# A change to a kernel

A Trainium2 kernel in Tile. Each change is traced through the code before it is run; then its result is given, and at the end why.

## The reference

~~~python
import numpy as np
import jax
import jax.numpy as jnp
def _softmax(x, axis=-1):
    return jax.nn.softmax(x, axis=axis)
def _gelu(x):
    return jax.nn.gelu(x, approximate=True)
def _silu(x):
    return jax.nn.silu(x)
def _sigmoid(x):
    return jax.nn.sigmoid(x)
def _layernorm(x, axis=-1, eps=1e-5):
    m = jnp.mean(x, axis=axis, keepdims=True)
    v = jnp.var(x, axis=axis, keepdims=True)
    return (x - m) / jnp.sqrt(v + eps)
def _scatter_add(tgt, idx, src, axis=0):
    return tgt.at[idx].add(src)
def _segment_sum(src, seg, n):
    return jax.ops.segment_sum(src, seg, n)
kernel_name = 'mk_conv_seq_d2_conv_nchw512_da11cf'
def setup_inputs(seed: int = 0):
    np.random.seed(seed)
    _w = jnp.asarray
    def _rec_inputs():
        import jax
        import jax.numpy as jnp
        _gk = jax.random.key(seed)
        x = -0.0002928 + 1 * jax.random.normal(jax.random.fold_in(_gk, 1), (8, 512, 32, 32), jnp.float32)
        return x
    x = _rec_inputs()
    def _L0_conv_setup():
        import jax, jax.numpy as jnp
        import numpy as np
        import math
        C = 512
        NUM_HEADS = 8
        HEAD_DIM = C // NUM_HEADS
        GROUPS = 8
        EPS = 1e-05
        key = jax.random.key(seed)
        ks = jax.random.split(key, 7)
        B, H, W = (8, 32, 32)
        x = jax.random.normal(ks[0], (B, C, H, W), dtype=jnp.float32)
        gn_scale = jax.random.normal(ks[1], (C,), dtype=jnp.float32) * 0.02 + 1.0
        gn_bias = jax.random.normal(ks[2], (C,), dtype=jnp.float32) * 0.02
        qkv_w = jax.random.normal(ks[3], (3 * C, C), dtype=jnp.float32) / math.sqrt(C)
        qkv_b = jax.random.normal(ks[4], (3 * C,), dtype=jnp.float32) * 0.02
        proj_w = jax.random.normal(ks[5], (C, C), dtype=jnp.float32) / math.sqrt(C)
        proj_b = jax.random.normal(ks[6], (C,), dtype=jnp.float32) * 0.02
        return {'x': x, 'gn_scale': gn_scale, 'gn_bias': gn_bias, 'qkv_w': qkv_w, 'qkv_b': qkv_b, 'proj_w': proj_w, 'proj_b': proj_b}
    _L0_conv_all = _L0_conv_setup()
    _L0_conv_in = {k: v for k, v in _L0_conv_all.items() if k in ('gn_scale', 'gn_bias', 'qkv_w', 'qkv_b', 'proj_w', 'proj_b', )}
    del _L0_conv_all
    def _L1_conv_setup():
        import jax, jax.numpy as jnp
        import numpy as np
        NUM_HEADS = 8
        NUM_GROUPS = 32
        EPS = 1e-05
        key = jax.random.key(seed)
        ks = jax.random.split(key, 7)
        B, C, H, W = (8, 512, 32, 32)
        x = jax.random.normal(ks[0], (B, C, H, W), dtype=jnp.float32)
        gn_w = jnp.ones((C,), dtype=jnp.float32)
        gn_b = jnp.zeros((C,), dtype=jnp.float32)
        qkv_w = jax.random.normal(ks[1], (3 * C, C), dtype=jnp.float32) * (1.0 / np.sqrt(C))
        qkv_b = jnp.zeros((3 * C,), dtype=jnp.float32)
        proj_w = jax.random.normal(ks[2], (C, C), dtype=jnp.float32) * (1.0 / np.sqrt(C))
        proj_b = jnp.zeros((C,), dtype=jnp.float32)
        return {'x': x, 'gn_w': gn_w, 'gn_b': gn_b, 'qkv_w': qkv_w, 'qkv_b': qkv_b, 'proj_w': proj_w, 'proj_b': proj_b}
    _L1_conv_all = _L1_conv_setup()
    _L1_conv_in = {k: v for k, v in _L1_conv_all.items() if k in ('gn_w', 'gn_b', 'qkv_w', 'qkv_b', 'proj_w', 'proj_b', )}
    del _L1_conv_all
    return {
        "x": x,
        "L0_conv_gn_scale": _L0_conv_in["gn_scale"],
        "L0_conv_gn_bias": _L0_conv_in["gn_bias"],
        "L0_conv_qkv_w": _L0_conv_in["qkv_w"],
        "L0_conv_qkv_b": _L0_conv_in["qkv_b"],
        "L0_conv_proj_w": _L0_conv_in["proj_w"],
        "L0_conv_proj_b": _L0_conv_in["proj_b"],
        "L1_conv_gn_w": _L1_conv_in["gn_w"],
        "L1_conv_gn_b": _L1_conv_in["gn_b"],
        "L1_conv_qkv_w": _L1_conv_in["qkv_w"],
        "L1_conv_qkv_b": _L1_conv_in["qkv_b"],
        "L1_conv_proj_w": _L1_conv_in["proj_w"],
        "L1_conv_proj_b": _L1_conv_in["proj_b"],
    }
def reference(x, L0_conv_gn_scale, L0_conv_gn_bias, L0_conv_qkv_w, L0_conv_qkv_b, L0_conv_proj_w, L0_conv_proj_b, L1_conv_gn_w, L1_conv_gn_b, L1_conv_qkv_w, L1_conv_qkv_b, L1_conv_proj_w, L1_conv_proj_b):
    import jax
    import jax.numpy as jnp
    def _L0_conv_ref(x, gn_scale, gn_bias, qkv_w, qkv_b, proj_w, proj_b):
        import jax, jax.numpy as jnp
        import numpy as np
        import math
        C = 512
        NUM_HEADS = 8
        HEAD_DIM = C // NUM_HEADS
        GROUPS = 8
        EPS = 1e-05
        B, C_, H, W = x.shape
        N = H * W
        residual = x
        xg = x.reshape(B, GROUPS, C_ // GROUPS * H * W)
        mean = xg.mean(axis=-1, keepdims=True)
        var = xg.var(axis=-1, keepdims=True)
        xn = ((xg - mean) * jax.lax.rsqrt(var + EPS)).reshape(B, C_, H, W)
        xn = xn * gn_scale[None, :, None, None] + gn_bias[None, :, None, None]
        xt = xn.reshape(B, C_, N)
        qkv = jnp.einsum('oc,bcn->bon', qkv_w, xt) + qkv_b[None, :, None]
        q, k, v = jnp.split(qkv, 3, axis=1)
        q = q.reshape(B, NUM_HEADS, HEAD_DIM, N)
        k = k.reshape(B, NUM_HEADS, HEAD_DIM, N)
        v = v.reshape(B, NUM_HEADS, HEAD_DIM, N)
        scale = 1.0 / math.sqrt(HEAD_DIM)
        attn = jnp.einsum('bhdi,bhdj->bhij', q, k) * scale
        attn = jax.nn.softmax(attn, axis=-1)
        out = jnp.einsum('bhij,bhdj->bhdi', attn, v)
        out = out.reshape(B, C_, N)
        out = jnp.einsum('oc,bcn->bon', proj_w, out) + proj_b[None, :, None]
        return out.reshape(B, C_, H, W) + residual
    def _L1_conv_ref(x, gn_w, gn_b, qkv_w, qkv_b, proj_w, proj_b):
        import jax, jax.numpy as jnp
        import numpy as np
        NUM_HEADS = 8
        NUM_GROUPS = 32
        EPS = 1e-05
        B, C, H, W = x.shape
        G = NUM_GROUPS
        hd = C // NUM_HEADS
        scale = hd ** (-0.5)
        xg = x.reshape(B, G, C // G, H, W)
        mean = xg.mean(axis=(2, 3, 4), keepdims=True)
        var = xg.var(axis=(2, 3, 4), keepdims=True)
        xn = ((xg - mean) * jax.lax.rsqrt(var + EPS)).reshape(B, C, H, W)
        xn = xn * gn_w[None, :, None, None] + gn_b[None, :, None, None]
        qkv = jnp.einsum('bchw,oc->bohw', xn, qkv_w) + qkv_b[None, :, None, None]
        qkv = qkv.reshape(B, 3, NUM_HEADS, hd, H * W).transpose(1, 0, 2, 4, 3)
        q, k, v = (qkv[0], qkv[1], qkv[2])
        attn = jax.nn.softmax(jnp.einsum('bhqd,bhkd->bhqk', q, k) * scale, axis=-1)
        out = jnp.einsum('bhqk,bhkd->bhqd', attn, v)
        out = out.transpose(0, 1, 3, 2).reshape(B, C, H, W)
        out = jnp.einsum('bchw,oc->bohw', out, proj_w) + proj_b[None, :, None, None]
        return out + x
    def _gn(v, G=32, eps=1e-5):
        B_, C_, H_, W_ = v.shape
        g = v.reshape(B_, G, C_ // G, H_, W_)
        m = jnp.mean(g, axis=(2, 3, 4), keepdims=True)
        s = jnp.var(g, axis=(2, 3, 4), keepdims=True)
        return ((g - m) / jnp.sqrt(s + eps)).reshape(v.shape)
    def _ln_c(v, eps=1e-6):
        m = jnp.mean(v, axis=1, keepdims=True)
        s = jnp.var(v, axis=1, keepdims=True)
        return (v - m) / jnp.sqrt(s + eps)
    def _ln_t(v, eps=1e-5):
        m = jnp.mean(v, axis=-1, keepdims=True)
        s = jnp.var(v, axis=-1, keepdims=True)
        return (v - m) / jnp.sqrt(s + eps)
    def _to_tokens(v):
        B_, C_, H_, W_ = v.shape
        return v.reshape(B_, C_, H_ * W_).transpose(0, 2, 1)
    def _from_tokens(t, like):
        B_, C_, H_, W_ = like.shape
        return t.transpose(0, 2, 1).reshape(B_, C_, H_, W_)
    x = _L0_conv_ref(x, L0_conv_gn_scale, L0_conv_gn_bias, L0_conv_qkv_w, L0_conv_qkv_b, L0_conv_proj_w, L0_conv_proj_b)
    x = _L1_conv_ref(x, L1_conv_gn_w, L1_conv_gn_b, L1_conv_qkv_w, L1_conv_qkv_b, L1_conv_proj_w, L1_conv_proj_b)
    return x
~~~

## The kernel

This version passes the check below. Parts that the changes do not touch are left out, as marked.

~~~python
import math
from collections import deque
from contextlib import ExitStack
from functools import partial
import concourse.bass as bass
import concourse.tile as tile
from concourse import mybir
from concourse.bass import ts
from concourse.masks import make_identity
F32 = mybir.dt.float32
I32 = mybir.dt.int32
AF = mybir.ActivationFunctionType
ALU = mybir.AluOpType
AX = mybir.AxisListType
DEP = mybir.DependencyInfo(mybir.DependencyClass.Sync, mybir.DependencyReason.DATA)
P = 128
HEADS = 8
EPS = 1e-5
GROUPS = (8, 32)
GAMMA, BETA, QB, KB, VB, PB = range(6)
SUM_MIN, SUM_MAX = 2.0**-20, 2.0**60
def name_of(i):
    return getattr(i, "ins", i).name
def fast_path(ctx, tc, x, qkv_wT, proj_wT, vecs, groups, out, flag):
    nc = tc.nc
    B, C, N = x.shape
    CC = C // P
    D = C // HEADS
    NT = N // P
    FD = 512
    NH = N // FD
    H = P // 2
    FD2 = FD // 2
    BL = 32
    SCALE = 1.0 / math.sqrt(D)
    INNER = (2, 3, 4)
    assert D == H and C == FD
    def pool(name, bufs, **kw):
        return ctx.enter_context(tc.tile_pool(name=name, bufs=bufs, **kw))
# ... lines 40 to 45 left out
    ppool = pool("ppool", 4)
    accpool = pool("accpool", 2)
    tpool = pool("tpool", 1)
    tmppool = pool("tmppool", 2)
    trpool = pool("trpool", 2)
    rbpool = pool("rbpool", 1)
    small = pool("small", 2)
    ps = pool("ps", 1, space=bass.MemoryType.PSUM)
    dram = pool("dram", 2, space=bass.MemoryType.DRAM)
    mids = pool("mids", 1, space=bass.MemoryType.DRAM)
    sbank = [ps.tile([P, 2, FD], F32, tag=f"s{i}", name=f"s{i}") for i in range(2)]
    apair = [ps.tile([P, 2, FD], F32, tag=f"a{i}", name=f"a{i}") for i in range(2)]
    abank = [apair[i // 2][:, i % 2, :] for i in range(4)]
    turns = [t[:, i, :] for i in range(2) for t in (*sbank, *apair)]
    vec = const.tile([P, 2, 6, CC], F32, name="vec")
    gmat = const.tile([P, 2, P], F32, name="gmat")
    ones = const.tile([P, H], F32, name="ones")
    half = const.tile([P, CC], F32, name="half")
    okay = const.tile([P, 2 * BL], F32, name="okay")
    asum = const.tile([P, 2 * B * CC], F32, name="asum")
    inner_left = [
        mids.tile([P, 2, len(INNER), 3, P], F32, tag=f"il{l}", name=f"il{l}") for l in range(2)
    ]
    mid = [mids.tile([C, N], F32, tag=f"mid{b}", name=f"mid{b}") for b in range(B)]
    units = [(l, b) for l in range(2) for b in range(B)]
    def gate(*insts):
        n = nc.tensor.nop(nofuse=True)
        n = getattr(n, "ins", n)
        for i in insts:
            tc.add_manual_dep(n, name_of(i), DEP, reason="tiles of the PE run independently")
    def load_x(u, tiles):
        l, b = units[u]
        src = x[b] if l == 0 else mid[b]
        for c in range(CC):
            nc.sync.dma_start(tiles[c], src[c * P : (c + 1) * P, :])
    def load_xn(u):
        t = xnpool.tile([P, CC, N], F32, tag="xn", name=f"xn_{u}")
        load_x(u, [t[:, c, :] for c in range(CC)])
        return t
    def load_res(u):
        tiles = [ppool.tile([P, N], F32, tag="p", name=f"x_{u}_{c}") for c in range(CC)]
        load_x(u, tiles)
        return tiles
    def load_weights(l):
        mats = []
        src = qkv_wT[l].rearrange("(c p) o -> p c o", p=P)
        for i in range(3):
            a = wpool.tile([P, CC, C], F32, tag=f"w{i}", name=f"w{i}_{l}")
            nc.sync.dma_start(a, src[:, :, i * C : (i + 1) * C])
            mats.append(a)
        return mats
    def mix_weights(l, mats, engine, first=0):
        lefts, parts = [], []
        add, sub = engine.tensor_add, engine.tensor_sub
        for i, a in enumerate(mats, first):
            a11, a12 = a[:, :2, :FD2], a[:, 2:, :FD2]
            a21, a22 = a[:, :2, FD2:], a[:, 2:, FD2:]
            s1, s2, s4 = (
                wpool.tile([P, 2, FD2], F32, tag=f"s{k}w{i}", name=f"s{k}w{i}_{l}")
                for k in (1, 2, 4)
            )
            parts += [
                partial(add, s1, a21, a22), partial(sub, s2, s1, a11),
                partial(sub, a21, a11, a21), partial(sub, s4, a12, s2),
            ]
            lefts.append({1: a11, 2: a12, 3: s4, 4: a22, 5: s1, 6: s2, 7: a21})
        return lefts, parts
    def mix_right(name, low, high):
        b11, b12 = low[:, :, :FD], low[:, :, FD:]
        b21, b22 = high[:, :, :FD], high[:, :, FD:]
        t1, t2, t4 = (
            tpool.tile([P, 2, FD], F32, tag=f"{name[0]}{k}", name=f"{name}_t{k}")
            for k in (1, 2, 4)
        )
        sub = nc.vector.tensor_sub
        parts = (
            partial(sub, t1, b12, b11), partial(sub, t2, b22, t1),
            partial(sub, t4, b21, t2), partial(sub, b12, b22, b12),
        )
        return {1: b11, 2: b21, 3: b22, 4: t4, 5: t1, 6: t2, 7: b12}, parts
    def mix_inner(u, right):
        gp = nc.gpsimd
        factors, parts = {}, []
        for k in INNER:
            b = right[k]
            b11, b12 = b[:, 0, :FD2], b[:, 0, FD2:]
            b21, b22 = b[:, 1, :FD2], b[:, 1, FD2:]
            t = ppool.tile([P, 4, FD2], F32, tag="p", name=f"r{k}_{u}")
            t1, t2, t3, t4 = (t[:, i, :] for i in range(4))
            parts += [
                partial(gp.tensor_sub, t1, b12, b11), partial(gp.tensor_sub, t2, b22, t1),
                partial(gp.tensor_sub, t3, b22, b12), partial(gp.tensor_sub, t4, b21, t2),
            ]
            factors[k] = {1: b11, 2: b21, 3: b22, 4: t4, 5: t1, 6: t2, 7: t3}
        return factors, parts
    def inner_lefts(k, left, made):
        a11, a12 = left[:, 0, :P], left[:, 1, :P]
        a21, a22 = left[:, 0, P:], left[:, 1, P:]
        s1, s2, s4 = (made[:, i, :] for i in range(3))
        return {1: a11, 2: a12, 3: s4, 4: a22, 5: s1, 6: s2, 7: a21}
    def mix_inner_left(l, lefts):
        add, sub = nc.gpsimd.tensor_add, nc.gpsimd.tensor_sub
        def part(n, k):
            t = tpool.tile([P, 2, FD], F32, tag=("o1", "o2", "o4")[n], name=f"l{k}_{l}")
            t = t.rearrange("p a b -> p (a b)")[:, : 6 * P].rearrange("p (i s o) -> p i s o", i=2, s=3)
            for i in range(2):
                left = lefts[i][k]
                a11, a12 = left[:, 0, :P], left[:, 1, :P]
                a21, a22 = left[:, 0, P:], left[:, 1, P:]
                s1, s2, s4 = (t[:, i, j, :] for j in range(3))
                add(s1, a21, a22)
                sub(s2, s1, a11)
                sub(a21, a11, a21)
                sub(s4, a12, s2)
                nc.sync.dma_start(inner_left[l][:, i, n], t[:, i])
        return [partial(part, n, k) for n, k in enumerate(INNER)]
    def load_inner_left(u):
        l, _ = units[u]
        flat = vpool.tile([P, NT, C], F32, tag="v", name=f"il_{u}").rearrange("p t o -> p (t o)")
        n = len(INNER) * 3 * P
        made = []
        for i in range(2):
            part = flat[:, i * n : (i + 1) * n].rearrange("p (k s o) -> p k s o", s=3, o=P)
            nc.sync.dma_start(part, inner_left[l][:, i])
            made.append({k: part[:, j] for j, k in enumerate(INNER)})
        return made, flat[:, NT * C - 2 * FD :].rearrange("p (a b) -> p a b", a=2)
    def load_proj(l, tag):
        w = wpool.tile([P, CC, C], F32, tag=tag, name=f"wproj_{l}_{tag}")
        nc.sync.dma_start(w, proj_wT[l].rearrange("(c p) o -> p c o", p=P))
        return w
    def norm_parts(u, xs):
        l, _ = units[u]
        st = {}
        def work(name):
            return small.tile([P, CC], F32, tag=name, name=f"{name}_{u}")
        def stats(c, h):
            if c == 0 and h == 0:
                st["stats"] = small.tile([P, CC, NH, 6], F32, tag="stats", name=f"stats_{u}")
                st["mv"] = small.tile([P, CC, 2], F32, tag="mv", name=f"mv_{u}")
            nc.vector.bn_stats(st["stats"][:, c, h, :], xs[:, c, ts(h, FD)])
        def aggregate():
            for c in range(CC):
                st["last"] = nc.vector.bn_aggr(
                    st["mv"][:, c, :], st["stats"][:, c, :, :].rearrange("p h s -> p (h s)")
                )
        def grouped(bank, rhs, *after):
            gate(*after)
            for r in range(2):
                rows = slice(r * H, (r + 1) * H)
                nc.tensor.matmul(
                    bank[rows, :CC], gmat[rows, l, rows], rhs[rows], start=True, stop=True
                )
        def means(bank, *after):
            grouped(bank, st["mv"][:, :, 0], st["last"], *after)
            mean = st["mean"] = work("mean")
            nc.vector.tensor_copy(mean, bank[:, :CC])
            d = work("d")
            nc.vector.tensor_sub(d, st["mv"][:, :, 0], mean)
            d2 = work("d2")
            nc.vector.tensor_mul(d2, d, d)
            e = st["e"] = work("e")
            st["last"] = nc.vector.tensor_add(e, d2, st["mv"][:, :, 1])
        def variances(bank, *after):
            grouped(bank, st["e"], st["last"], *after)
            var = st["var"] = work("var")
            st["last"] = nc.vector.tensor_scalar_add(var, bank[:, :CC], EPS)
            y = st["y"] = work("y")
            nc.gpsimd.tensor_tensor(y, var, half, ALU.pow)
# ... lines 214 to 229 left out
        def apply(c, h):
            cols = xs[:, c, ts(h, FD)]
            nc.scalar.activation(
                cols, cols, AF.Identity,
                bias=st["shift"][:, c : c + 1], scale=st["scale"][:, c : c + 1],
            )
        def apply_now(c):
            nc.vector.tensor_scalar(
                xs[:, c, :], xs[:, c, :], st["scale"][:, c : c + 1], st["shift"][:, c : c + 1],
                ALU.mult, ALU.add,
            )
        return st, stats, aggregate, means, variances, scales, apply, apply_now
    def norm_now(u, xs, between):
        _, stats, aggregate, means, variances, scales, apply, apply_now = norm_parts(u, xs)
# ... lines 244 to 249 left out
        for part in between:
# ... lines 251 to 259 left out
    def blocks(name, left, right, tokens, c11, others, done, u3, inner=None, rests=None):
        bx, by, bz = apair[0], sbank[0], apair[1]
        sums = []
        def products(bank, k, start, stop):
            a, b = left[k], right[k]
            for i in range(4 if tokens else 2):
                if tokens:
                    dst = bank[:, i // 2, (i % 2) * FD2 : (i % 2 + 1) * FD2]
                else:
                    dst = bank[:, i, :]
                for c in range(2):
                    at, moving = (b, a) if tokens else (a, b)
                    nc.tensor.matmul(
                        dst, at[:, c, ts(i, P)], moving[:, c, :],
                        start=start and c == 0 and not (tokens and i % 2),
                        stop=stop and c == 1, skip_group_check=True,
                    )
        def last_products(bank, k, one, two):
            if inner is None:
                products(bank, k, False, True)
                return None
            left, right = inner[k]
            one, two = one[:, 0, :FD2], two[:, 0, :FD2]
            tag = ("o1", "o2", "o4")[INNER.index(k)]
            rest = tpool.tile([P, 2, FD], F32, tag=tag, name=f"m{k}_{name}")
            def product(j, dst, start, stop):
                nc.tensor.matmul(
                    dst, left[j], right[j], start=start, stop=stop, skip_group_check=True
                )
            product(1, one, True, False)
# ... lines 290 to 294 left out
            product(5, two, True, True)
            nc.scalar.copy(rest[:, 1, FD2:], two)
            product(4, bank[:, 1, :FD2], False, True)
            product(7, one, False, True)
            nc.scalar.copy(rest[:, 1, :FD2], one)
            return rest
        def add_rest(r, h, rest):
            if rest is not None:
                add = nc.gpsimd.tensor_add
                add(rest[:, 0, FD2:], rest[:, 0, FD2:], rest[:, 1, FD2:])
                add(rest[:, 1, FD2:], rest[:, 1, :FD2], rest[:, 1, FD2:])
                rests(r, h, rest)
        def work(pool, tag, k):
            sums.append(pool.tile([P, 2, FD], F32, tag=tag, name=f"{k}_{name}"))
            return sums[-1]
# ... lines 310 to 317 left out
        rest = last_products(bx, 2, sbank[1], bz)
# ... lines 319 to 331 left out
        rest = last_products(by, 4, bx, sbank[1])
# ... lines 333 to 335 left out
        rest = last_products(bz, 3, sbank[1], bx)
        others(0, 1, bz, u2)
        add_rest(0, 1, rest)
        done(sums)
    def projections(w, rest):
        u = w.u
        l, _ = units[u]
        w.last = {"q": [], "k": [], "v": []}
        g = 0
        def done(_):
            nonlocal g
            g += 1
            for part in rest.get(g, ()):
                part()
        for sel, bias in (("q", QB), ("k", KB)):
            tiles = [
                qkpool.tile([P, N], F32, tag=sel, name=f"{sel}_{u}_{pr}") for pr in range(CC)
            ]
            def c11(bank):
                for i in range(2):
                    w.last[sel].append(
                        nc.scalar.activation(
                            tiles[i][:, :FD], bank[:, i, :], AF.Identity,
                            bias=vec[:, l, bias, i : i + 1],
                        )
                    )
            def others(r, h, bank, more):
                for i in range(2):
                    pr = 2 * r + i
                    w.last[sel].append(
                        nc.vector.scalar_tensor_tensor(
                            tiles[pr][:, ts(h, FD)], bank[:, i, :], vec[:, l, bias, pr : pr + 1],
                            more[:, i, :], ALU.add, ALU.add,
                        )
                    )
            def rests(r, h, rest):
                for i in range(2):
                    cols = tiles[2 * r + i][:, ts(h, FD)]
                    w.last[sel].append(nc.gpsimd.tensor_add(cols, cols, rest[:, i, :]))
            i = "qk".index(sel)
            left, inner, u3 = w.lefts[i], None, (ppool, "p")
            if w.inner:
                made, u3 = w.made
                inner = {
                    k: (inner_lefts(k, left[k], made[i][k]), w.inner[k]) for k in INNER
                }
            blocks(f"{sel}_{u}", left, w.right, False, c11, others, done, u3, inner, rests)
            setattr(w, sel, tiles)
        w.v = vpool.tile([P, NT, C], F32, tag="v", name=f"v_{u}")
        def of_tokens(t):
            return t.rearrange("p a (b o) -> p (a b) o", b=2)
        def v11(bank):
            w.last["v"].append(nc.scalar.copy(w.v[:, : NT // 2, :FD2], of_tokens(bank)))
        def v_others(r, h, bank, more):
            w.last["v"].append(
                nc.vector.tensor_add(
                    w.v[:, ts(h, NT // 2), ts(r, FD2)], of_tokens(bank), of_tokens(more)
                )
            )
        blocks(f"v_{u}", w.lefts[2], w.right, True, v11, v_others, done, (ppool, "p"))
    def project(w, after):
        l, b = units[w.u]
        dst = mid[b] if l == 0 else out[b]
        g = 0
        def plus(to, o, cols, more):
            return nc.vector.scalar_tensor_tensor(
                to, cols, vec[:, l, PB, o : o + 1], more, ALU.add, ALU.add
            )
        def done(sums):
            nonlocal g
            g += 1
            for i in range(2):
                if g == 2:
                    u2 = sums[1][:, i, :]
                    plus(u2, i, w.res[i][:, FD:], u2)
                elif g == 4:
                    u3 = sums[2][:, i, :]
                    plus(u3, 2 + i, w.res[2 + i][:, FD:], u3)
                elif g == 5:
                    p1 = sums[0][:, i, :]
                    plus(p1, 2 + i, w.res[2 + i][:, :FD], p1)
            after(g)
        def store(o, h):
            nc.sync.dma_start(dst[o * P : (o + 1) * P, ts(h, FD)], w.res[o][:, ts(h, FD)])
        def c11(bank):
            for i in range(2):
                cols = w.res[i][:, :FD]
                plus(cols, i, bank[:, i, :], cols)
                store(i, 0)
        def others(r, h, bank, more):
            for i in range(2):
                o = 2 * r + i
                w.evac[h] = nc.vector.tensor_add(
                    w.res[o][:, ts(h, FD)], bank[:, i, :], more[:, i, :]
                )
                store(o, h)
        w.evac = [None, None]
        blocks(f"o_{w.u}", w.left, w.right_o, False, c11, others, done, (rbpool, "rb"))
    def project_last(w, rest):
        l, b = units[w.u]
        dst = mid[b] if l == 0 else out[b]
        def products(g, c):
            o, h = divmod(g, NH)
            nc.tensor.matmul(
                turns[g], w.wproj[:, c, ts(o, P)], w.ao[c // 2][:, c % 2, ts(h, FD)],
                start=(c == 0), stop=(c == CC - 1),
            )
        for g in range(CC * NH):
            for c in range(CC - 1):
                products(g, c)
        for part in rest:
            part()
        for g in range(CC * NH):
            o, h = divmod(g, NH)
            products(g, CC - 1)
            cols = w.res[o][:, ts(h, FD)]
            nc.vector.scalar_tensor_tensor(
                cols, turns[g], vec[:, l, PB, o : o + 1], cols, ALU.add, ALU.add
            )
            nc.sync.dma_start(dst[o * P : (o + 1) * P, ts(h, FD)], cols)
    def attention(w, at_step, at_end):
        u = w.u
        w.ao = [
            aopool.tile([P, 2, N], F32, tag=f"ao{i}", name=f"ao_{u}_{i}") for i in range(2)
        ]
        n_chunks = CC * NH
        n_steps = n_chunks * NT
        state = {"exp": [], "p": [], "free": [[], []], "acc": {}}
        def scores(s):
            c, t = divmod(s, NT)
            pr, qh = divmod(c, NH)
            if s < 6:
                bank = (*sbank, apair[1])[s % 3]
                before = state["exp"][s - 3 : s - 2] if s >= 3 else []
            elif s == n_steps - 1:
                bank = apair[0]
                before = state["free"][0]
            else:
                bank = sbank[s % 2]
                before = [state["exp"][s - (3 if s < 8 else 2)]]
            if s == 0:
                before = before + w.last["q"] + w.last["k"] + (w.evac_before[:1] or w.last["v"])
            elif s == 2:
                before = before + w.evac_before
            gate(*before)
            for j in range(2):
                for e in range(2):
                    nc.tensor.matmul(
                        bank[e * H : (e + 1) * H, j, :],
                        w.k[pr][j * H : (j + 1) * H, t * P + e * H : t * P + (e + 1) * H],
                        w.q[pr][j * H : (j + 1) * H, ts(qh, FD)],
                        start=True,
                        stop=True,
                    )
            p = ppool.tile([P, 2, FD], F32, tag="p", name=f"p_{u}_{s}")
            exp = nc.scalar.activation(p, bank, AF.Exp, scale=SCALE)
            state["exp"].append(exp)
            state["p"].append(p)
            return p
        def products(s):
            p = state["p"][s]
            c, t = divmod(s, NT)
            pr, qh = divmod(c, NH)
            banks = abank[2 * (c % 2) : 2 * (c % 2) + 2]
            before = [state["exp"][s]]
            if t == 0:
                before += state["free"][c % 2]
            if s == 0:
                before += w.last["v"] + w.evac_before
            gate(*before)
            for r in range(2):
                rows = slice(r * H, (r + 1) * H)
                for j in range(2):
                    lo = pr * P + j * D
                    nc.tensor.matmul(
                        banks[r][j * H : (j + 1) * H, :],
                        w.v[rows, t, lo : lo + D],
                        p[rows, j, :],
                        start=(t == 0),
                        stop=(t == NT - 1),
                    )
        def summed(s, p):
            c, t = divmod(s, NT)
            if t == 0:
                state["first"] = p
                return
            acc = state["acc"].get(c)
            if t == 1:
                acc = accpool.tile([P, 2, FD], F32, tag="acc", name=f"acc_{u}_{c}")
                state["acc"][c] = acc
                nc.vector.tensor_add(acc, state["first"], p)
            else:
                nc.vector.tensor_add(acc, acc, p)
        def evacuate(c):
            pr, qh = divmod(c, NH)
            banks = abank[2 * (c % 2) : 2 * (c % 2) + 2]
            tmp = tmppool.tile([P, FD], F32, tag="tmp", name=f"tmp_{u}_{c}")
            i0 = nc.scalar.copy(tmp, banks[0])
            i1 = nc.vector.tensor_add(w.ao[pr // 2][:, pr % 2, ts(qh, FD)], banks[1], tmp)
            state["free"][c % 2] = [i0, i1]
        def transposed(c):
            tr = trpool.tile([P, 2, FD], F32, tag="tr", name=f"tr_{u}_{c}")
            nc.vector.transpose(tr, state["acc"].pop(c))
            state["tr"] = tr
        def reduced(c):
            pr, qh = divmod(c, NH)
            if qh == 0:
                state["red"] = small.tile([P, 2, NH, FD // BL], F32, tag="red", name=f"red_{u}_{pr}")
# ... lines 544 to 547 left out
            if qh == NH - 1:
                lt = small.tile([BL, P // BL - 1, 2 * BL], F32, tag="lt", name=f"lt_{u}_{pr}")
# ... lines 550 to 554 left out
        def reciprocals(pr):
            def work(name):
                return small.tile([BL, 2 * BL], F32, tag=name, name=f"{name}_{u}_{pr}", bufs=1)
            lt = state["lt"]
            one, two, tot, rows, rec = map(work, ("one", "two", "tot", "rows", "rec"))
            nc.vector.tensor_add(
                one, state["red"][:BL].rearrange("i j h f -> i (j h f)"), lt[:, 0, :]
            )
            nc.vector.tensor_add(two, lt[:, 1, :], lt[:, 2, :])
            nc.vector.tensor_add(tot, one, two)
            nc.vector.transpose(rows, tot)
            nc.vector.reciprocal(rec, rows)
            ok = okay[:BL]
            nc.vector.scalar_tensor_tensor(ok, tot, SUM_MAX, ok, ALU.is_le, ALU.mult)
            nc.vector.scalar_tensor_tensor(ok, tot, SUM_MIN, ok, ALU.is_ge, ALU.mult)
            drec = dram.tile([2, N], F32, tag="drec", name=f"drec_{u}_{pr}")
            nc.sync.dma_start(
                drec.rearrange("j (p i) -> p j i", i=BL), rec.rearrange("p (j i) -> p j i", i=BL)
            )
            rb = rbpool.tile([P, N], F32, tag="rb", name=f"rb_{u}_{pr}")
            for j in range(2):
                nc.sync.dma_start(
                    rb[j * H : (j + 1) * H, :], drec[j : j + 1, :].to_broadcast([H, N])
                )
            state["rb"] = rb
        def divide(pr):
            col = u * CC + pr
            nc.vector.scalar_tensor_tensor(
                w.ao[pr // 2][:, pr % 2, :], w.ao[pr // 2][:, pr % 2, :], 1.0, state["rb"], ALU.mult, ALU.mult,
                accum_out=asum[:, col : col + 1],
            )
        def add_bias(pr, h):
            cols = w.ao[pr // 2][:, pr % 2, ts(h, FD)]
            nc.scalar.activation(
                cols, cols, AF.Identity, bias=vec[:, units[u][0], VB, pr : pr + 1]
            )
# ... lines 591 to 619 left out
        reduced(n_chunks - 1)
        def divide_last():
            divide(CC - 1)
            for h in range(NH):
                add_bias(CC - 1, h)
        mixing = []
        def mix(*which):
            if not mixing:
                w.right_o, parts = mix_right(f"o_{u}", *w.ao)
                mixing.extend(parts)
            for i in which:
                mixing[i]()
        return {
            4: [lambda: reciprocals(CC - 1)], 10: [divide_last],
            17: [partial(mix, 0, 1)], 19: [partial(mix, 2)], 20: [partial(mix, 3)],
        }
    xn = load_xn(0)
    nc.sync.dma_start(vec, vecs.rearrange("p (l v c) -> p l v c", l=2, v=6))
    nc.sync.dma_start(gmat, groups.rearrange("l p m -> p l m"))
    lefts, mixing_w = mix_weights(0, load_weights(0), nc.vector)
    (left_o,), mixing_o = mix_weights(0, [load_proj(0, "wproj")], nc.vector, 3)
# ... lines 641 to 644 left out
    right, mixing = mix_right("x_0", xn[:, :2], xn[:, 2:])
    for part in mixing[:2]:
        part()
    rest = {g: mixing_w[2 * i + 2 : 2 * i + 4] for i, g in enumerate((1, 3, 5, 8, 10))}
    rest[12] = mixing_o
    old = None
    for u in range(2 * B):
        w = Unit()
        w.u, w.right, w.lefts, w.inner = u, right, lefts, None
        w.evac_before = []
        rest.setdefault(2, []).extend([mixing[3], mixing[2]])
        if u > 0:
            w.made = old.made_next
            w.inner, parts = mix_inner(u, right)
            for part in parts[:-4]:
                part()
            rest[2].extend(parts[-4:])
        if u == B + 1:
            rest[16] = mixing_o
        projections(w, rest)
        if old is not None:
            old.res = load_res(old.u)
        nxt = None
        if u + 1 < 2 * B:
# ... lines 669 to 675 left out
        if u == B - 1:
            lefts, mixing_w = mix_weights(1, load_weights(1), nc.gpsimd)
            for part in mixing_w:
                part()
        left_parts = mix_inner_left(units[u + 1][0], lefts) if u in (0, B - 1) else ()
        def stats_of(*which):
            for i in which if nxt is not None else ():
                nxt[1](i // NH, i % NH)
        if old is not None:
            old.left = left_o
            stats_after = {3: (0, 1, 2), 4: (3,), 6: (4, 5), 7: (6, 7)}
            project(old, lambda g: stats_of(*stats_after.get(g, ())))
            w.evac_before = old.evac
            if old.u == B - 1:
                (left_o,), mixing_o = mix_weights(1, [load_proj(1, "wproj")], nc.vector, 3)
        late = 1 if u == 0 else 0
        def at_step(s, state):
            if nxt is None:
# ... lines 694 to 717 left out
        def at_end():
            if u + 1 < 2 * B:
                w.made_next = load_inner_left(u + 1)
        rest = attention(w, at_step, at_end)
        old = w
    both = const.tile([P, 1], F32, name="both")
    def verdict():
        fin = small.tile([P, 2 * B * CC], F32, tag="fin", name="fin", bufs=1)
        nc.vector.tensor_scalar(fin, asum, 0.0, 0.0, ALU.mult, ALU.is_equal)
        low = small.tile([P, 2], F32, tag="low", name="low", bufs=1)
        nc.vector.tensor_reduce(low[:, 0:1], fin, AX.X, ALU.min)
        nc.vector.tensor_reduce(low[:, 1:2], okay, AX.X, ALU.min)
        nc.vector.tensor_mul(both, low[:, 0:1], low[:, 1:2])
    project_last(old, [part for g in (4, 10) for part in rest[g]] + [verdict])
    nc.tensor.matmul(turns[0][:1, :1], both, ones[:, :1], start=True, stop=True)
    nc.scalar.copy(flag, turns[0][:1, :1])
def general_path(ctx, tc, x, qkv_wT, proj_wT, vecs, groups, out):
    nc = tc.nc
    B, C, N = x.shape
    CC = C // P
    D = C // HEADS
    NT = N // P
    FD = 512
    NH = N // FD
    QC = 256
    KT = FD // P
    SCALE = 1.0 / math.sqrt(D)
    def pool(name, bufs, **kw):
        return ctx.enter_context(tc.tile_pool(name="g" + name, bufs=bufs, **kw))
# ... lines 747 to 757 left out
    def bank(name):
        return ps_1.tile([P, FD], F32, tag="bank", name="g" + name)
    vec = const.tile([P, 2, 6, CC], F32, name="gvec")
    nc.sync.dma_start(vec, vecs.rearrange("p (l v c) -> p l v c", l=2, v=6))
    gmat = const.tile([P, 2, P], F32, name="ggmat")
    nc.sync.dma_start(gmat, groups.rearrange("l p m -> p l m"))
    wqkv, wproj = [], []
    for l in range(2):
        w = const.tile([P, CC, 3 * C], F32, name=f"gwqkv_{l}")
        nc.sync.dma_start(w, qkv_wT[l].rearrange("(c p) o -> p c o", p=P))
        wqkv.append(w)
        w = const.tile([P, CC, C], F32, name=f"gwproj_{l}")
        nc.sync.dma_start(w, proj_wT[l].rearrange("(c p) o -> p c o", p=P))
        wproj.append(w)
    ident = const.tile([P, P], F32, name="gident")
    make_identity(nc, ident)
    def group_norm(l, xs):
        def work(name, *shape):
            return small.tile([P, *(shape or (CC,))], F32, tag=name, name=f"g{name}_{l}")
# ... lines 777 to 800 left out
        s1 = work("s1")
        nc.vector.tensor_mul(s1, var, r0)
        s2 = work("s2")
# ... lines 804 to 815 left out
        for c in range(CC):
            t = xnpool.tile([P, N], F32, tag="xn", name=f"gxn_{l}_{c}")
# ... lines 818 to 822 left out
    def layer(l, b, xs):
        xn = group_norm(l, xs)
        vT = []
        for t in range(NT):
# ... lines 827 to 832 left out
            v = vpool.tile([P, C], F32, tag="v", name=f"gv_{l}_{t}")
# ... lines 834 to 836 left out
        for pr in range(CC):
            q = qkpool.tile([P, N], F32, tag="q", name=f"gq_{l}_{pr}")
            k = qkpool.tile([P, N], F32, tag="k", name=f"gk_{l}_{pr}")
            ao = aopool.tile([P, N], F32, tag="ao", name=f"gao_{l}_{pr}")
# ... lines 841 to 859 left out
            for chunk in range(N // QC):
                pav = bank(f"pav_{l}_{pr}_{chunk}")
                for j in range(2):
                    rows = slice(j * D, (j + 1) * D)
                    pts = ptpool.tile([P, NT, QC], F32, tag="pts", name=f"gpts_{l}_{pr}_{chunk}_{j}")
                    for col in range(QC // P):
                        i = chunk * (QC // P) + col
                        name = f"{l}_{pr}_{i}_{j}"
                        s = ps_s.tile([P, N], F32, tag="s", name=f"gs_{name}")
# ... lines 869 to 873 left out
                        nmax = small.tile([P, 1], F32, tag="nmax", name=f"gnmax_{name}")
                        nc.vector.tensor_reduce(nmax, s, AX.X, ALU.max, negate=True)
                        p = ppool.tile([P, N], F32, tag="p", name=f"gp_{name}")
                        sums = small.tile([P, 1], F32, tag="sums", name=f"gsums_{name}")
                        nc.scalar.activation(p, s, AF.Exp, bias=nmax, accum_out=sums)
                        rsum = small.tile([P, 1], F32, tag="rsum", name=f"grsum_{name}")
# ... lines 880 to 910 left out
    with tc.For_i(0, B, 1) as b:
        xs = []
        for c in range(CC):
            t = xpool.tile([P, N], F32, tag="x", name=f"gx_{c}")
# ... lines 915 to 922 left out
def attention_blocks_kernel(tc, x, qkv_wT, proj_wT, vecs, groups, out):
    nc = tc.nc
    with tc.tile_pool(name="flag", bufs=1) as keep:
        flag = keep.tile([1, 1], I32, name="flag")
        with ExitStack() as ctx:
            ctx.enter_context(tc.manual_schedule())
            fast_path(ctx, tc, x, qkv_wT, proj_wT, vecs, groups, out, flag)
        good = nc.values_load(flag[0:1, 0:1], min_val=0, max_val=P)
        with tc.If(good < P, preferred_fallthrough_block=False):
            with ExitStack() as ctx:
                general_path(ctx, tc, x, qkv_wT, proj_wT, vecs, groups, out)
def kernel(**inputs):
# ... lines 935 to 938 left out
    B, C, H, W = given["x"].shape
# ... lines 940 to 962 left out
    aps = {
        name: nc.dram_tensor(name, a.shape, mybir.dt.from_np(a.dtype), kind="ExternalInput").ap()
        for name, a in arrays.items()
    }
    out = nc.dram_tensor("out_dram", (B, C, H * W), F32, kind="ExternalOutput").ap()
# ... lines 968 to 980 left out
~~~

## The check

Each version is built for the chip and then run in the instruction-level simulator with its race detector on. The run must end, and the outputs must be finite and agree with the reference within bounds. A version can fail by a data race, a semaphore race, a deadlock, NaN or inf, wrong values, a read of memory that it has not written, or a refusal by the build. The simulator fills memory that was never written with NaN and refuses most reads of bytes that still belong to an earlier tile. Tile gives a tile its slot at its first write; tiles of one tag take their slots in the order in which the code first writes them, while other ready work may be reordered; a deadlock over slots is found when the kernel is built.

## Change 1, to the kernel above

~~~diff
--- before.py
+++ after.py
@@ -46,7 +46,7 @@
     ppool = pool("ppool", 4)
     accpool = pool("accpool", 2)
     tpool = pool("tpool", 1)
-    tmppool = pool("tmppool", 2)
+    tmppool = pool("tmppool", 1)
     trpool = pool("trpool", 2)
     rbpool = pool("rbpool", 1)
     small = pool("small", 2)
@@ -63,9 +63,10 @@
     half = const.tile([P, CC], F32, name="half")
     okay = const.tile([P, 2 * BL], F32, name="okay")
     asum = const.tile([P, 2 * B * CC], F32, name="asum")
-    inner_left = [
-        mids.tile([P, 2, len(INNER), 3, P], F32, tag=f"il{l}", name=f"il{l}") for l in range(2)
-    ]
+    inner_left, inner_left_o = (
+        [mids.tile([P, n, len(INNER), 3, P], F32, tag=f"il{l}{n}", name=f"il{l}{n}") for l in range(2)]
+        for n in (2, 1)
+    )
     mid = [mids.tile([C, N], F32, tag=f"mid{b}", name=f"mid{b}") for b in range(B)]
     units = [(l, b) for l in range(2) for b in range(B)]
     def gate(*insts):
@@ -113,16 +114,16 @@
     def mix_right(name, low, high):
         b11, b12 = low[:, :, :FD], low[:, :, FD:]
         b21, b22 = high[:, :, :FD], high[:, :, FD:]
-        t1, t2, t4 = (
-            tpool.tile([P, 2, FD], F32, tag=f"{name[0]}{k}", name=f"{name}_t{k}")
-            for k in (1, 2, 4)
-        )
-        sub = nc.vector.tensor_sub
-        parts = (
-            partial(sub, t1, b12, b11), partial(sub, t2, b22, t1),
-            partial(sub, t4, b21, t2), partial(sub, b12, b22, b12),
-        )
-        return {1: b11, 2: b21, 3: b22, 4: t4, 5: t1, 6: t2, 7: b12}, parts
+        factors = {1: b11, 2: b21, 3: b22, 7: b12}
+        def part(i):
+            if i == 0:
+                for k, n in ((5, 1), (6, 2), (4, 4)):
+                    factors[k] = tpool.tile([P, 2, FD], F32, tag=f"{name[0]}{n}", name=f"{name}_t{n}")
+            t1, t2, t4 = (factors[k] for k in (5, 6, 4))
+            nc.vector.tensor_sub(
+                *((t1, b12, b11), (t2, b22, t1), (t4, b21, t2), (b12, b22, b12))[i]
+            )
+        return factors, [partial(part, i) for i in range(4)]
     def mix_inner(u, right):
         gp = nc.gpsimd
         factors, parts = {}, []
@@ -141,15 +142,28 @@
     def inner_lefts(k, left, made):
         a11, a12 = left[:, 0, :P], left[:, 1, :P]
         a21, a22 = left[:, 0, P:], left[:, 1, P:]
-        s1, s2, s4 = (made[:, i, :] for i in range(3))
+        s1, s2, s4 = made
         return {1: a11, 2: a12, 3: s4, 4: a22, 5: s1, 6: s2, 7: a21}
-    def mix_inner_left(l, lefts):
+    def mix_inner_o(u, right, k):
+        sub = nc.gpsimd.tensor_sub
+        b = right[k]
+        b11, b12 = b[:, 0, :FD2], b[:, 0, FD2:]
+        b21, b22 = b[:, 1, :FD2], b[:, 1, FD2:]
+        tag = {2: "x2", 3: "x1", 4: "x4"}[k]
+        t = tpool.tile([P, 4, FD2], F32, tag=tag, name=f"ro{k}_{u}")
+        t1, t2, t4 = (t[:, i, :] for i in range(3))
+        sub(t1, b12, b11)
+        sub(t2, b22, t1)
+        sub(b12, b22, b12)
+        sub(t4, b21, t2)
+        return {1: b11, 2: b21, 3: b22, 4: t4, 5: t1, 6: t2, 7: b12}, t[:, 3, :]
+    def mix_inner_left(l, lefts, dst):
         add, sub = nc.gpsimd.tensor_add, nc.gpsimd.tensor_sub
         def part(n, k):
             t = tpool.tile([P, 2, FD], F32, tag=("o1", "o2", "o4")[n], name=f"l{k}_{l}")
             t = t.rearrange("p a b -> p (a b)")[:, : 6 * P].rearrange("p (i s o) -> p i s o", i=2, s=3)
-            for i in range(2):
-                left = lefts[i][k]
+            for i, left in enumerate(lefts):
+                left = left[k]
                 a11, a12 = left[:, 0, :P], left[:, 1, :P]
                 a21, a22 = left[:, 0, P:], left[:, 1, P:]
                 s1, s2, s4 = (t[:, i, j, :] for j in range(3))
@@ -157,7 +171,7 @@
                 sub(s2, s1, a11)
                 sub(a21, a11, a21)
                 sub(s4, a12, s2)
-                nc.sync.dma_start(inner_left[l][:, i, n], t[:, i])
+                nc.sync.dma_start(dst[l][:, i, n], t[:, i])
         return [partial(part, n, k) for n, k in enumerate(INNER)]
     def load_inner_left(u):
         l, _ = units[u]
@@ -167,7 +181,7 @@
         for i in range(2):
             part = flat[:, i * n : (i + 1) * n].rearrange("p (k s o) -> p k s o", s=3, o=P)
             nc.sync.dma_start(part, inner_left[l][:, i])
-            made.append({k: part[:, j] for j, k in enumerate(INNER)})
+            made.append({k: [part[:, j, i, :] for i in range(3)] for j, k in enumerate(INNER)})
         return made, flat[:, NT * C - 2 * FD :].rearrange("p (a b) -> p a b", a=2)
     def load_proj(l, tag):
         w = wpool.tile([P, CC, C], F32, tag=tag, name=f"wproj_{l}_{tag}")
@@ -257,9 +271,10 @@
                 apply(c, h)
     class Unit:
         pass
-    def blocks(name, left, right, tokens, c11, others, done, u3, inner=None, rests=None):
+    def blocks(name, left, right, tokens, c11, others, done, u3, inner=None, rests=None,
+               rests_in=None):
         bx, by, bz = apair[0], sbank[0], apair[1]
-        sums = []
+        sums, taken = [], []
         def products(bank, k, start, stop):
             a, b = left[k], right[k]
             for i in range(4 if tokens else 2):
@@ -280,8 +295,8 @@
                 return None
             left, right = inner[k]
             one, two = one[:, 0, :FD2], two[:, 0, :FD2]
-            tag = ("o1", "o2", "o4")[INNER.index(k)]
-            rest = tpool.tile([P, 2, FD], F32, tag=tag, name=f"m{k}_{name}")
+            at, tag = rests_in[k]
+            rest = at.tile([P, 2, FD], F32, tag=tag, name=f"m{k}_{name}")
             def product(j, dst, start, stop):
                 nc.tensor.matmul(
                     dst, left[j], right[j], start=start, stop=stop, skip_group_check=True
@@ -296,7 +311,7 @@
             nc.scalar.copy(rest[:, 1, FD2:], two)
             product(4, bank[:, 1, :FD2], False, True)
             product(7, one, False, True)
-            nc.scalar.copy(rest[:, 1, :FD2], one)
+            taken.append(nc.scalar.copy(rest[:, 1, :FD2], one))
             return rest
         def add_rest(r, h, rest):
             if rest is not None:
@@ -337,6 +352,7 @@
         others(0, 1, bz, u2)
         add_rest(0, 1, rest)
         done(sums)
+        return taken[-1:]
     def projections(w, rest):
         u = w.u
         l, _ = units[u]
@@ -379,7 +395,10 @@
                 inner = {
                     k: (inner_lefts(k, left[k], made[i][k]), w.inner[k]) for k in INNER
                 }
-            blocks(f"{sel}_{u}", left, w.right, False, c11, others, done, u3, inner, rests)
+            blocks(
+                f"{sel}_{u}", left, w.right, False, c11, others, done, u3, inner, rests,
+                {k: (tpool, tag) for k, tag in zip(INNER, ("o1", "o2", "o4"))},
+            )
             setattr(w, sel, tiles)
         w.v = vpool.tile([P, NT, C], F32, tag="v", name=f"v_{u}")
         def of_tokens(t):
@@ -421,16 +440,27 @@
             for i in range(2):
                 cols = w.res[i][:, :FD]
                 plus(cols, i, bank[:, i, :], cols)
-                store(i, 0)
+                if not w.inner_o:
+                    store(i, 0)
         def others(r, h, bank, more):
             for i in range(2):
                 o = 2 * r + i
                 w.evac[h] = nc.vector.tensor_add(
                     w.res[o][:, ts(h, FD)], bank[:, i, :], more[:, i, :]
                 )
+                if not w.inner_o:
+                    store(o, h)
+        def rests(r, h, rest):
+            for i in range(2):
+                o = 2 * r + i
+                cols = w.res[o][:, ts(h, FD)]
+                nc.gpsimd.tensor_add(cols, cols, rest[:, i, :])
                 store(o, h)
         w.evac = [None, None]
-        blocks(f"o_{w.u}", w.left, w.right_o, False, c11, others, done, (rbpool, "rb"))
+        w.taken = blocks(
+            f"o_{w.u}", w.left, w.right_o, False, c11, others, done, (rbpool, "rb"), w.inner_o, rests,
+            {2: (tmppool, "tmp"), 4: (tmppool, "tmp"), 3: (accpool, "acc")},
+        )
     def project_last(w, rest):
         l, b = units[w.u]
         dst = mid[b] if l == 0 else out[b]
@@ -461,6 +491,7 @@
         n_chunks = CC * NH
         n_steps = n_chunks * NT
         state = {"exp": [], "p": [], "free": [[], []], "acc": {}}
+        tmps = tmppool.tile([P, 2, FD], F32, tag="tmp", name=f"tmp_{u}")
         def scores(s):
             c, t = divmod(s, NT)
             pr, qh = divmod(c, NH)
@@ -475,6 +506,8 @@
                 before = [state["exp"][s - (3 if s < 8 else 2)]]
             if s == 0:
                 before = before + w.last["q"] + w.last["k"] + (w.evac_before[:1] or w.last["v"])
+            elif s == 1:
+                before = before + w.taken_before
             elif s == 2:
                 before = before + w.evac_before
             gate(*before)
@@ -501,7 +534,7 @@
             if t == 0:
                 before += state["free"][c % 2]
             if s == 0:
-                before += w.last["v"] + w.evac_before
+                before += w.last["v"] + w.evac_before + w.taken_before
             gate(*before)
             for r in range(2):
                 rows = slice(r * H, (r + 1) * H)
@@ -529,7 +562,7 @@
         def evacuate(c):
             pr, qh = divmod(c, NH)
             banks = abank[2 * (c % 2) : 2 * (c % 2) + 2]
-            tmp = tmppool.tile([P, FD], F32, tag="tmp", name=f"tmp_{u}_{c}")
+            tmp = tmps[:, c % 2, :]
             i0 = nc.scalar.copy(tmp, banks[0])
             i1 = nc.vector.tensor_add(w.ao[pr // 2][:, pr % 2, ts(qh, FD)], banks[1], tmp)
             state["free"][c % 2] = [i0, i1]
@@ -622,17 +655,36 @@
             divide(CC - 1)
             for h in range(NH):
                 add_bias(CC - 1, h)
-        mixing = []
-        def mix(*which):
-            if not mixing:
-                w.right_o, parts = mix_right(f"o_{u}", *w.ao)
-                mixing.extend(parts)
-            for i in which:
-                mixing[i]()
-        return {
-            4: [lambda: reciprocals(CC - 1)], 10: [divide_last],
-            17: [partial(mix, 0, 1)], 19: [partial(mix, 2)], 20: [partial(mix, 3)],
-        }
+        w.right_o, mixing = mix_right(f"o_{u}", *w.ao)
+        w.inner_o = None
+        parts = {4: [lambda: reciprocals(CC - 1)], 10: [divide_last], 17: mixing[:2], 18: mixing[2:3],
+                 19: mixing[3:]}
+        if u in (0, B):
+            return parts
+        w.inner_o = {}
+        l, _ = units[u]
+        src = inner_left_o[l].rearrange("p i k s o -> p (i k s) o")
+        lefts = []
+        def load_left():
+            n = 2 * FD // P
+            t = trpool.tile([P, n, P], F32, tag="tr", name=f"lo_{u}")
+            nc.sync.dma_start(t, src[:, :n, :])
+            lefts.extend(t[:, i, :] for i in range(n))
+        def mix_inner(k):
+            right, room = mix_inner_o(u, w.right_o, k)
+            if k == INNER[-1]:
+                lefts.append(room[:, :P])
+                nc.sync.dma_start(lefts[-1], src[:, len(lefts) - 1, :])
+            w.inner_o[k] = right
+        def finish():
+            for i, k in enumerate(INNER):
+                w.inner_o[k] = (inner_lefts(k, w.left[k], lefts[3 * i : 3 * i + 3]), w.inner_o[k])
+        parts[15] = [load_left]
+        parts[18] += [partial(mix_inner, 2)]
+        parts[19] += [partial(mix_inner, 3)]
+        parts[20] = [partial(mix_inner, 4)]
+        w.finish = finish
+        return parts
     xn = load_xn(0)
     nc.sync.dma_start(vec, vecs.rearrange("p (l v c) -> p l v c", l=2, v=6))
     nc.sync.dma_start(gmat, groups.rearrange("l p m -> p l m"))
@@ -651,7 +703,7 @@
     for u in range(2 * B):
         w = Unit()
         w.u, w.right, w.lefts, w.inner = u, right, lefts, None
-        w.evac_before = []
+        w.evac_before, w.taken_before = [], []
         rest.setdefault(2, []).extend([mixing[3], mixing[2]])
         if u > 0:
             w.made = old.made_next
@@ -660,7 +712,7 @@
                 part()
             rest[2].extend(parts[-4:])
         if u == B + 1:
-            rest[16] = mixing_o
+            rest.setdefault(16, []).extend(mixing_o)
         projections(w, rest)
         if old is not None:
             old.res = load_res(old.u)
@@ -677,15 +729,21 @@
             lefts, mixing_w = mix_weights(1, load_weights(1), nc.gpsimd)
             for part in mixing_w:
                 part()
-        left_parts = mix_inner_left(units[u + 1][0], lefts) if u in (0, B - 1) else ()
+        left_parts = ()
+        if u in (0, B - 1):
+            left_parts = mix_inner_left(units[u + 1][0], lefts[:2], inner_left)
+        elif u in (1, B + 1):
+            left_parts = mix_inner_left(units[u][0], [left_o], inner_left_o)
         def stats_of(*which):
             for i in which if nxt is not None else ():
                 nxt[1](i // NH, i % NH)
         if old is not None:
             old.left = left_o
+            if old.inner_o is not None:
+                old.finish()
             stats_after = {3: (0, 1, 2), 4: (3,), 6: (4, 5), 7: (6, 7)}
             project(old, lambda g: stats_of(*stats_after.get(g, ())))
-            w.evac_before = old.evac
+            w.evac_before, w.taken_before = old.evac, old.taken
             if old.u == B - 1:
                 (left_o,), mixing_o = mix_weights(1, [load_proj(1, "wproj")], nc.vector, 3)
         late = 1 if u == 0 else 0
~~~

### Trace

1. Hunks in the diff's order.
 - `tmppool` goes from 2 buffers to 1.
 - `inner_left` becomes two DRAM lists: `il{l}2` and `il{l}1`.
 - `mix_right` allocates its three `tpool` tiles inside part 0.
 - `inner_lefts` unpacks a list. `mix_inner_o` is new and takes tags `x2`, `x1`, `x4`.
 - `mix_inner_left` takes a list of lefts and a destination. `load_inner_left` builds lists.
 - `blocks` gains `rests_in`, collects `taken` and returns `taken[-1:]`. `projections` passes the old `o1`, `o2`, `o4` tags.
 - `project`: stores become conditional, a `rests` callback is added, and rests go in `tmp`, `tmp`, `acc`.
 - `attention`: one `tmps` tile per unit, gates on `taken_before`, and new parts at groups 15 to 20.
 - Main loop: `taken_before`, `setdefault(16, ...)`, `left_parts` for units 1 and B+1, and `old.finish()`.

2. DRAM names. In the generator each list is built while its own `n` is current, so the tags are `il02`, `il12`, `il01`, `il11`. With n=1 the shape is [P,1,3,3,P]; `"p i k s o -> p (i k s) o"` gives 9 blocks. `load_left` takes n = 2*512/128 = 8 blocks into a `tr` tile of 8*128 = 1024 floats, the old `tr` size. Block 8 goes to `room[:, :P]`, with `len(lefts) - 1` = 8 after the append. `lefts[3*i : 3*i+3]` then yields s1, s2, s4 of each k, the order in which `dst[l][:, i, n]` was written. The indices agree.

3. Is `factors[4]` present before it is read? `mix_inner(u, right)` indexes `right[4]` at the top of an iteration. For unit 0 there is no inner, though `mixing[:2]` has run anyway. For later units the calling lines are in the left-out part of the loop and `at_step`. For `right_o`, part 0 runs at group 17, and `mix_inner_o` first indexes `right[2]` at 18 and `right[4]` at 20. Closed for the printed callers.

4. In-place mixing in `mix_inner_o`. For k=2, `sub(b12, b22, b12)` overwrites part of ao[1][:, :, :512]. Its only other reader is t4 = b21 - t2, which is `mixing[2]`, placed before it in `parts[18]`. For k=3, b22 is overwritten at 19 after `mixing[3]`. For k=4, t4 is overwritten at 20. `last_products` with an inner uses only `inner[k]`, so the whole factor is not needed afterwards. The list slices are new lists, so `+=` does not alter `mixing`. Closed.

5. Tags `x2`, `x1`, `x4` have one slot each. Their earlier tiles are t2, t1, t4 of the current unit, last read by v products 6, 5 and 4. Those are groups 16 to 20 if the seven products go 1, 6, 2, 7, 5, 4, 3. The first, second, fourth and fifth calls are in left-out lines of `blocks`, but the `done` in `project` (u2 at 2, u3 at 4) fits. No cycle is visible; this is not fully provable.

6. `tmp` with one buffer. Tile m2 is read by `rests` before `rest` is reassigned by `last_products(by, 4, ...)`. Then m4 takes the slot, then `tmps` at `evacuate(0)`. The earlier `tmps` is last read in the previous attention. Each new first write waits only on readers earlier in the code. `acc` has two slots, and m3 precedes `acc_u_0`. `tr` has `lo_u` plus one more slot. No deadlock here.

7. PSUM scratch. `last_products(bz, 3, sbank[1], bx)` leaves ACT copies reading `sbank[1]` and `apair[0]`. The copy of `one` is last on ACT, whose queue is strict FIFO by the Trainium skill's PSUM page. Scores at s=1 write `sbank[1]` and gate on `taken_before`; products at s=0 write `apair[0]` and gate on it too. s=0 on `sbank[0]` keeps `evac_before[:1]`. For units without inner, `taken[-1:]` is []. Operands of `mix_inner_o` and `rests` on GpSimd are SBUF tiles, so no PSUM access arises.

8. Left factors. At u=1, `project(0)` is written with unmixed `left_o`, and the parts that mix it belong to the attention that follows. At u=B+1 the same holds for layer 1, with `mixing_o` at group 16. The calls of `left_parts` are in the left-out `at_step`.

9. Stores in `project`: does every quarter of `w.res` still reach `dst`? There are four quarters (r,h). Before the change `c11` stored (0,0) and `others` stored the other three. Now both stores stand behind `if not w.inner_o`, and `store(o, h)` is otherwise reached only from `rests`. For unit 1, `w.inner_o` holds keys 2, 3, 4 and is truthy.

10. Who calls `rests`? Only `add_rest`, when `rest is not None`, and a rest comes only from `last_products`, where `inner[k]` has keys 2, 3, 4. Product 2 is a12*b21 and belongs to c11, quarter (0,0). Product 4 is a22*t4 and belongs to c21, quarter (1,0). Product 3 is s4*b22 and belongs to c12; the printed tail is `others(0, 1, bz, u2)`, `add_rest(0, 1, rest)`. The fourth quarter is c22 = p1 + p6 + p7 + p5 = u3 + p5, with none of 2, 3, 4 in it.

11. Could c22 be stored elsewhere? `done` at g=4 adds bias and residual of rows `2 + i`, columns `FD:` into u3, so u3 is the `more` of (1,1), and the evacuation is `others` with r=1, h=1. That callback writes `w.res[2..3][:, 512:]` and then skips the store. The left-out lines of `blocks` can reach `store` only through these callbacks. In q and k the missing rest is harmless, because `others` writes the final SBUF tile; here the DMA is lost.

12. Consequence. For units 1 to 7, `mid[b][256:512, 512:1024]` is written by no DMA. Unit 0 stores everything because its `inner_o` is None. Layer 1 unit 9 runs `load_x` with `src = mid[1]`, reading rows c=2,3 over all 1024 columns: 256*512 floats never written. `mid` has one tile per b, written only by unit b's stores, so no earlier data lies there; the simulator holds NaN. The same quarter of `out` is lost for units 9 to 14.

13. Would the fallback hide it? NaN through the norm reaches `asum`, `fin` becomes 0, and `general_path` would rewrite `out`. That comes after the unwritten read and its NaN, so it does not undo the fault.

14. Weighing. The lost store of quarter (1,1) follows on every schedule. The slot order in step 5 is only unproven. The first consequence met is the load of `mid[1]` bytes that nothing wrote. If the simulator lets that DMA copy the fill, NaN in the norm of unit 9 is next. The forecast is a failure by a read of never-written memory, with NaN on the way as the nearest alternative.

Verdict before the run: it reads memory that it has not written, or goes out of bounds (chance of passing: 7 in 100).

### Result

The version produced NaN or inf.

~~~text
NonfiniteError: mid1_122 has 65536 nan elements, 50%
~~~

## Trying a fix

Steps 9 to 12 found this fault: `mid1_122` is `mid[1]`, whose quarter (1,1) unit 1 never stores. A `load_x` of one 128 by 1024 row block, c=2 or 3, meets 128 * 512 = 65536 NaN elements, 50% of that block.

~~~diff
--- before.py
+++ after.py
@@ -449,5 +449,5 @@
                     w.res[o][:, ts(h, FD)], bank[:, i, :], more[:, i, :]
                 )
-                if not w.inner_o:
+                if not w.inner_o or (r, h) == (1, 1):
                     store(o, h)
         def rests(r, h, rest):
~~~

Quarter (1,1) needs none of products 2, 3 and 4, so its value is final after `others`, and the added condition stores both of its tiles once. The other three quarters still go out from `rests`. No tile or slot is added. The remaining risk is a fault that the NaN hid: the unprinted calls in `blocks` and `at_step`, or the rounding of a further level of mixing. Chance of passing: 85 in 100.

The patched version passed the check.

The pass confirms that the missing store of quarter (1,1) was the only fault that the check met. The patched version was not run on a chip. The patch cures the fault: `others` leaves that quarter final, and its store follows at once. It adds no waits beyond those that Tile gives the restored stores, and it gives up no part of the change. That `others` is called with r=1, h=1 rests on left-out lines of `blocks`, as step 11 inferred it.

## Why change 1 failed

The rule comes from the code: each quarter of `w.res` has to be stored after the last write to it. In a unit with `inner_o`, the last writer is `rests` for three quarters and `others` for the fourth. Before the change `project` had no inner split, so `c11` and `others` were always last and stored without a condition.

A chip would be harmed (not run). Whatever those bytes held before would go into layer 1, and the same quarter of `out` is skipped for units 9 to 14. Only if the flag trips does `general_path` rewrite `out`.

The trace in hindsight. Steps 9 to 12 decided it. Step 12 counts both row blocks, c=2 and c=3, and the message counts one of them, in agreement. Step 14 ranked the unwritten read above the NaN that it carries; the message reports the NaN, which step 14 held as the nearest alternative. Steps 3, 5 and 8 rested on left-out lines, and step 5's product order was inferred. The patched version's pass, with those parts unchanged, settles their doubts for the check only.

To carry over. When a change moves the store of a result from one callback to a later correction callback, list every output block and confirm that a store still follows its last write, including for blocks that need no correction and for which the later callback is never called.
